# A change to a kernel

A Trainium2 kernel in raw Bass. Each change is traced through the code before it is run; then its result is given, and at the end why.

## The inputs

From the reference program:

~~~python
kernel_name = 'mk_adj_preln_d1_adj_r2_3d62bc'
_drawn_inputs = setup_inputs
def setup_inputs(seed: int=0):
    np.random.seed(seed)
    _w = jnp.asarray
    def _rec_inputs():
        import jax
        import jax.numpy as jnp
        _gk = jax.random.key(seed)
        x = 7.22e-05 + 1 * jax.random.normal(jax.random.fold_in(_gk, 1), (64, 128, 128), jnp.float32)
        _a = jax.random.bernoulli(jax.random.fold_in(_gk, 2), 0.03125, (64, 128, 128))
        _a = jnp.logical_or(_a, jnp.swapaxes(_a, -1, -2))
        _a = jnp.logical_or(_a, jnp.eye(128, dtype=bool))
        _af = _a.astype(jnp.float32)
        adj = _af
        _nm = jnp.ones((64, 128), dtype=bool)
        nodemask = jnp.where(_nm, 1.0, 0.0).astype(jnp.float32)
        return (x, adj, nodemask)
    x, adj, nodemask = _rec_inputs()
    def _L0_gnn_setup():
        import jax, jax.numpy as jnp
        import numpy as np
        B, N, D, C, L = (64, 256, 128, 128, 5)
        EDGE_P = 0.02
        def _gru_cell(m, h, w_ih, w_hh, b_ih, b_hh):
            gi = m @ w_ih.T + b_ih
            gh = h @ w_hh.T + b_hh
            i_r, i_z, i_n = jnp.split(gi, 3, axis=-1)
            h_r, h_z, h_n = jnp.split(gh, 3, axis=-1)
            r = jax.nn.sigmoid(i_r + h_r)
            z = jax.nn.sigmoid(i_z + h_z)
            n = jnp.tanh(i_n + r * h_n)
            return (1.0 - z) * n + z * h
        key = jax.random.key(seed)
        ks = jax.random.split(key, 8)
        x = jax.random.normal(ks[0], (B, N, D), dtype=jnp.float32)
        adj = (jax.random.uniform(ks[1], (B, N, N)) < EDGE_P).astype(jnp.float32)
        mask = jnp.ones((B, N), dtype=jnp.float32)
        s = 1.0 / np.sqrt(C).astype(np.float32)
        weight = jax.random.uniform(ks[2], (L, C, C), minval=-s, maxval=s, dtype=jnp.float32)
        w_ih = jax.random.uniform(ks[3], (3 * C, C), minval=-s, maxval=s, dtype=jnp.float32)
        w_hh = jax.random.uniform(ks[4], (3 * C, C), minval=-s, maxval=s, dtype=jnp.float32)
        b_ih = jax.random.uniform(ks[5], (3 * C,), minval=-s, maxval=s, dtype=jnp.float32)
        b_hh = jax.random.uniform(ks[6], (3 * C,), minval=-s, maxval=s, dtype=jnp.float32)
        return dict(x=x, adj=adj, mask=mask, weight=weight, w_ih=w_ih, w_hh=w_hh, b_ih=b_ih, b_hh=b_hh)
    _L0_gnn_all = _L0_gnn_setup()
    _L0_gnn_in = {k: v for k, v in _L0_gnn_all.items() if k in ('weight', 'w_ih', 'w_hh', 'b_ih', 'b_hh')}
    del _L0_gnn_all
    return {'x': x, 'adj': adj, 'nodemask': nodemask, 'L0_gnn_weight': _L0_gnn_in['weight'], 'L0_gnn_w_ih': _L0_gnn_in['w_ih'], 'L0_gnn_w_hh': _L0_gnn_in['w_hh'], 'L0_gnn_b_ih': _L0_gnn_in['b_ih'], 'L0_gnn_b_hh': _L0_gnn_in['b_hh']}
def setup_inputs(seed=0):
    import zlib
    import numpy as np
    out = dict(_drawn_inputs(seed))
    spreads = {}
    factors = {}
    for name, (base, spread) in spreads.items():
        noise = np.random.default_rng([zlib.crc32(name.encode()), seed]).standard_normal(out[name].shape)
        drawn = base * np.exp(spread * noise) if base else spread * noise
        out[name] = jnp.asarray(drawn.astype(out[name].dtype))
    for name, factor in factors.items():
        out[name] = (out[name] * factor).astype(out[name].dtype)
    return out
~~~

## The kernel

This version passes the check below. Lines that stand in the diff are not repeated here, as marked.

~~~python
from contextlib import ExitStack
import concourse.bass as bass
from concourse import mybir
ALU = mybir.AluOpType
ACT = mybir.ActivationFunctionType
F32 = mybir.dt.float32
F32R = mybir.dt.float32r
F16 = mybir.dt.float16
P = 128
GRAPHS = 4
COLS = GRAPHS * P
SLOTS = 4
GATES = 3
EPS = 1e-5
NAT_SCALE = 2.0 ** 11
DMA = 16
FIRST, MIDDLE, LAST = range(3)
def gnn_kernel(nc, x, adj, mask, weight_t, w_ih_t, w_hh_t, b_ih, b_hh, out):
    B, L = x.shape[0], weight_t.shape[1]
    GROUPS = B // GRAPHS
    WAVES = GROUPS // SLOTS
# ... lines 22 to 27 stand in the diff
    out_g = out.rearrange("(g b) n d -> g n b d", b=GRAPHS)
    with ExitStack() as ctx:
        def sb(name, shape, dt=F32):
            return ctx.enter_context(nc.sbuf_tensor(name, shape, dt))
        def bank(name):
            return ctx.enter_context(nc.psum_tensor(name, [P, COLS], F32))
        def sem(name):
            return ctx.enter_context(nc.semaphore(name))
        wt = sb("wt", [P, L, P])
        wih = sb("wih", [P, GATES * P])
        whh = sb("whh", [P, GATES * P])
        whh_hl = sb("whh_hl", [P, V], F32R)
        v_all = sb("v_all", [P, L * V], F32R)
        v_cur = sb("v_cur", [P, V], F32R)
        bih = sb("bih", [P, GATES])
        bhh = sb("bhh", [P, GATES])
        bsum = sb("bsum", [P, GATES])
# ... lines 45 to 51 stand in the diff
        edges = [sb(f"edges{s}", [P, COLS], F16) for s in range(SLOTS)]
        hT = [sb(f"hT{s}", [P, COLS]) for s in range(SLOTS)]
        hT_hi = [sb(f"hT_hi{s}", [P, COLS], F32R) for s in range(SLOTS)]
        hT_lo = [sb(f"hT_lo{s}", [P, COLS], F32R) for s in range(SLOTS)]
        y = [sb(f"y{s}", [P, GRAPHS, P]) for s in range(SLOTS)]
        def pair(name, dt=F32):
            return [sb(f"{name}{i}", [P, COLS], dt) for i in range(2)]
# ... lines 59 to 71 stand in the diff
        ps_r = [bank("ps_r0"), bank("ps_r1")]
        ps_z, ps_hn, ps_in = bank("ps_z"), bank("ps_hn"), bank("ps_in")
        ps_v = [ps_in, ps_hn, ps_z, ps_r[1], ps_out]
        w_loaded, wih_loaded, whh_loaded, b_loaded = sem("w_loaded"), sem("wih_loaded"), sem("whh_loaded"), sem("b_loaded")
        x_loaded = [sem(f"x_loaded{s}") for s in range(SLOTS)]
        adj_loaded = [sem(f"adj_loaded{s}") for s in range(SLOTS)]
        res_loaded = [sem(f"res_loaded{s}") for s in range(SLOTS)]
        stored = [sem(f"stored{s}") for s in range(SLOTS)]
        zeroed, ident_ready, bias_ready = sem("zeroed"), sem("ident_ready"), sem("bias_ready")
        whh_hi_ready, whh_lo_ready = sem("whh_hi_ready"), sem("whh_lo_ready")
        v_done, v_hi_ready, v_lo_ready = sem("v_done"), sem("v_hi_ready"), sem("v_lo_ready")
        t_done, agg_done = sem("t_done"), sem("agg_done")
        r_done, z_done, hn_done, in_done = sem("r_done"), sem("z_done"), sem("hn_done"), sem("in_done")
        nat_hi_ready, nat_lo_ready = sem("nat_hi_ready"), sem("nat_lo_ready")
        agg_hi_ready, agg_lo_ready = sem("agg_hi_ready"), sem("agg_lo_ready")
        r_ready, z_ready, n_ready = sem("r_ready"), sem("z_ready"), sem("n_ready")
        rhn_ready, pre_n_ready = sem("rhn_ready"), sem("pre_n_ready")
        diff_ready, zdiff_ready, h_ready = sem("diff_ready"), sem("zdiff_ready"), sem("h_ready")
# ... lines 90 to 103 stand in the diff
            return w * ITEMS + layer * SLOTS + s
        def keeps(kind, s):
            return {FIRST: s >= 2, MIDDLE: True, LAST: s < 2}[kind]
        def kept(w, layer, s):
            return w * KEPT + layer * SLOTS + s
# ... lines 109 to 115 stand in the diff
                rest(w, True)
                body(FIRST, w + 1, 0, True, True)
            rest(WAVES - 1, False)
        def finished(kind, w, s, ago):
            if kind == LAST and s >= ago:
                return w, s - ago
            if kind == FIRST and s < ago and not (isinstance(w, int) and w == 0):
                return w - 1, s + SLOTS - ago
            return None
        def entering(kind, w, s, after, ahead):
            if kind == FIRST and s + ahead < SLOTS:
                return w, s + ahead
            if kind == LAST and after and 0 <= s + ahead - SLOTS < SLOTS:
                return w + 1, s + ahead - SLOTS
            return None
        def takes_x(kind, s, after):
            return (kind == FIRST and s < SLOTS - 1) or (kind == LAST and s == SLOTS - 1 and after)
        block = ctx.enter_context(nc.Block())
        @block.sync
# ... lines 135 to 141 stand in the diff
                    g = w * SLOTS + s
# ... lines 143 to 152 stand in the diff
                for s in range(SLOTS):
                    sp.wait_ge(y_ready, w * SLOTS + s + 1)
                    sp.dma_start(out_g[w * SLOTS + s], y[s][:, :, :]).then_inc(stored[s], DMA)
            for s in range(SLOTS):
                load(0, s)
            wave(0, False, True)
            with sp.Fori(1, WAVES - 1) as w:
                wave(w, True, True)
            wave(WAVES - 1, True, False)
            for s in range(SLOTS):
                sp.wait_ge(stored[s], WAVES * DMA)
        @block.tensor
        def _(pe):
            def aggregate(k, s):
                pe.wait_ge(nat_lo_ready, k + 1)
                for b in range(GRAPHS):
                    for part, nat in enumerate((nat_hi[s % 2], nat_lo[s % 2])):
                        last = nc.tensor.matmul(graph(ps_agg, b), graph(nat, b), graph(edges[s], b),
                                                start=(part == 0), stop=(part == 1))
                last.then_inc(agg_done, 1)
            def product(ps, gate, w_hl, hi, lo, start, stop):
                hi_cols, lo_cols = (slice(at, at + P) for at in (gate * P, (GATES + gate) * P))
                nc.tensor.matmul(ps[:, :], w_hl[:, hi_cols], hi[:, :], start=start, stop=False)
                nc.tensor.matmul(ps[:, :], w_hl[:, lo_cols], hi[:, :], start=False, stop=False)
                return nc.tensor.matmul(ps[:, :], w_hl[:, hi_cols], lo[:, :], start=False, stop=stop)
            def output(w, s, k_last):
                pe.wait_ge(h_ready, k_last + 1)
                if not (isinstance(w, int) and w == 0 and s == 0):
                    pe.wait_ge(y_ready, w * SLOTS + s)
                for b in range(GRAPHS):
                    last = nc.tensor.transpose(graph(ps_out, b), graph(hT[s], b), ident[:, :])
                last.then_inc(out_done, 1)
            def body(kind, w, layer, before, after):
# ... lines 186 to 197 stand in the diff
                        if kind == FIRST:
                            pe.wait_ge(h0T_hi_ready, w * SLOTS + s + 1)
                        for b in range(GRAPHS):
                            last = nc.tensor.transpose(graph(ps_t, b), graph(src, b), ident[:, :])
                        last.then_inc(t_done, 1)
                    if kind == FIRST:
                        pe.wait_ge(h0T_lo_ready, w * SLOTS + s + 1)
                        if not before and s == 0:
                            pe.wait_ge(whh_lo_ready, 1)
                            pe.wait_ge(v_lo_ready, L)
                    else:
                        pe.wait_ge(h_lo_ready, kept(w, layer - 1, s + 1))
                    if before or s >= 2:
                        pe.wait_ge(r_ready, k - 1)
                    product(ps_r[s % 2], 0, whh_hl, hT_hi[s], hT_lo[s], True, False)
                    if before or s >= 1:
                        pe.wait_ge(z_ready, k)
                    product(ps_z, 1, whh_hl, hT_hi[s], hT_lo[s], True, False)
                    if before or s >= 1:
                        pe.wait_ge(rhn_ready, k)
                    product(ps_hn, 2, whh_hl, hT_hi[s], hT_lo[s], True, True).then_inc(hn_done, 1)
                    if has_next:
                        if takes_x(kind, s, after):
                            gw, gs = entering(kind, w, s, after, 1)
                            pe.wait_ge(edges_ready, gw * SLOTS + gs + 1)
                        pe.wait_ge(agg_lo_ready, k + 1)
                        aggregate(k + 1, nxt)
                    else:
                        pe.wait_ge(agg_lo_ready, k + 1)
                    if s == 0:
                        pe.wait_ge(v_cur_ready, w * L + layer + 1)
                    ah, al = agg_hi[s % 2], agg_lo[s % 2]
                    product(ps_r[s % 2], 0, v_cur, ah, al, False, True).then_inc(r_done, 1)
                    product(ps_z, 1, v_cur, ah, al, False, True).then_inc(z_done, 1)
                    if before or s >= 1:
                        pe.wait_ge(pre_n_ready, k)
                    product(ps_in, 2, v_cur, ah, al, True, True).then_inc(in_done, 1)
                    group = finished(kind, w, s, 2)
                    if group:
                        output(*group, k - 2)
            def v_product(layer):
                nc.tensor.matmul(ps_v[layer][:, 0:GATES * P], wt[:, layer, :], wih[:, :],
                                 start=True, stop=True).then_inc(v_done, 1)
            pe.wait_ge(w_loaded, DMA)
# ... lines 242 to 250 stand in the diff
            pe.wait_ge(edges_ready, 1)
            aggregate(0, 0)
            v_product(L - 1)
            layers(pe, body)
            for s in (SLOTS - 2, SLOTS - 1):
# ... lines 256 to 279 stand in the diff
                    act.wait_ge(in_done, k - 1)
                nc.scalar.copy(agg_hi[s % 2][:, :], ps_agg[:, :]).then_inc(agg_hi_ready, 1)
            def tanh(k, s, free):
                act.wait_ge(pre_n_ready, k + 1)
                if free:
                    act.wait_ge(h_ready, k - 1)
                nc.scalar.activation(n_sb[s % 2][:, :], t_sb[s % 2][:, :], ACT.Tanh,
                                     bias=bih[:, 2:3]).then_inc(n_ready, 1)
            def body(kind, w, layer, before, after):
# ... lines 289 to 313 stand in the diff
                    if before or s >= 2:
                        act.wait_ge(rhn_ready, k - 1)
                    nc.scalar.activation(r_sb[s % 2][:, :], ps_r[s % 2][:, :], ACT.Sigmoid,
                                         bias=bsum[:, 0:1]).then_inc(r_ready, 1)
                    act.wait_ge(z_done, k + 1)
                    if before or s >= 2:
                        act.wait_ge(zdiff_ready, k - 1)
                    nc.scalar.activation(z_sb[s % 2][:, :], ps_z[:, :], ACT.Sigmoid,
                                         bias=bsum[:, 1:2]).then_inc(z_ready, 1)
            act.dma_start(wih[:, :], w_ih_t).then_inc(wih_loaded, DMA)
            act.dma_start(wt[:, :, :], weight_t).then_inc(w_loaded, DMA)
            act.dma_start(whh[:, :], w_hh_t).then_inc(whh_loaded, DMA)
            act.dma_start(bih[:, :], b_ih).then_inc(b_loaded, DMA)
            act.dma_start(bhh[:, :], b_hh).then_inc(b_loaded, DMA)
            act.wait_ge(zeroed, 1)
            nc.scalar.activation(table_out[:, :], table_in[:, :], ACT.Sigmoid)
# ... lines 330 to 347 stand in the diff
        @block.vector
        def _(dve):
            def edge_matrix(w, s):
                dve.wait_ge(adj_loaded[s], (w + 1) * DMA)
                if not (isinstance(w, int) and w == 0):
                    dve.wait_ge(agg_done, item(w - 1, L - 1, s) + 1)
# ... lines 354 to 388 stand in the diff
                if free:
                    dve.wait_ge(in_done, k - 1)
                nc.vector.tensor_tensor(agg_lo[s % 2][:, :], ps_agg[:, :], agg_hi[s % 2][:, :].bitcast(F32),
                                        ALU.subtract).then_inc(agg_lo_ready, 1)
            def pre_n(k, s):
                dve.wait_ge(in_done, k + 1)
                dve.wait_ge(rhn_ready, k + 1)
                nc.vector.tensor_tensor(t_sb[s % 2][:, :], ps_in[:, :], t_sb[s % 2][:, :],
                                        ALU.add).then_inc(pre_n_ready, 1)
            def zdiff(k, s):
                dve.wait_ge(diff_ready, k + 1)
                dve.wait_ge(z_ready, k + 1)
                nc.vector.tensor_tensor(d_sb[s % 2][:, :], z_sb[s % 2][:, :], d_sb[s % 2][:, :],
                                        ALU.mult).then_inc(zdiff_ready, 1)
            def output(w, s):
                g = w * SLOTS + s
                dve.wait_ge(out_done, g + 1)
                dve.wait_ge(res_loaded[s], (w + 1) * 2 * DMA)
                if not (isinstance(w, int) and w == 0):
                    dve.wait_ge(stored[s], w * DMA)
                for b in range(GRAPHS):
                    last = nc.vector.scalar_tensor_tensor(out=y[s][:, b, :], in0=graph(ps_out, b),
                                                          scalar=mask_s[s][:, b:b + 1], in1=x_res[s][:, b, :],
                                                          op0=ALU.mult, op1=ALU.add)
                last.then_inc(y_ready, 1)
            def body(kind, w, layer, before, after):
# ... lines 415 to 427 stand in the diff
                        nc.vector.tensor_copy(v_cur[:, :], v_all[:, bass.ds(layer * V, V)]).then_inc(v_cur_ready, 1)
# ... lines 429 to 446 stand in the diff
                        dve.wait_ge(n_ready, k - 1)
# ... lines 448 to 455 stand in the diff
                                               scalar=1 / NAT_SCALE, in1=v_part(layer, 0).bitcast(F32),
# ... lines 457 to 479 stand in the diff
            output(WAVES - 1, SLOTS - 2)
            zdiff(WAVES * ITEMS - 1, SLOTS - 1)
            output(WAVES - 1, SLOTS - 1)
        @block.gpsimd
# ... lines 484 to 490 stand in the diff
                nc.gpsimd.tensor_tensor(d_sb[s % 2][:, :], hT[s][:, :], n_sb[s % 2][:, :],
                                        ALU.subtract).then_inc(diff_ready, 1)
            def update(k, s):
                pool.wait_ge(zdiff_ready, k + 1)
                nc.gpsimd.tensor_tensor(hT[s][:, :], n_sb[s % 2][:, :], d_sb[s % 2][:, :],
                                        ALU.add).then_inc(h_ready, 1)
            def low(s):
                return nc.gpsimd.tensor_tensor(hT_lo[s][:, :], hT[s][:, :], hT_hi[s][:, :].bitcast(F32), ALU.subtract)
            def take_h0(w, s):
                pool.wait_ge(h0T_hi_ready, w * SLOTS + s + 1)
                low(s).then_inc(h0T_lo_ready, 1)
            def body(kind, w, layer, before, after):
                for s in range(SLOTS):
# ... lines 504 to 521 stand in the diff
            nc.gpsimd.affine_select(out=ident[:, :], in_=ident[:, :], compare_op=ALU.not_equal, fill=1.0, base=0,
                                    pattern=[[-1, P]], channel_multiplier=1).then_inc(ident_ready, 1)
# ... lines 524 to 533 stand in the diff
def kernel(x, adj, nodemask, L0_gnn_weight, L0_gnn_w_ih, L0_gnn_w_hh, L0_gnn_b_ih, L0_gnn_b_hh):
    import numpy as np
    import concourse.bacc as bacc
    from concourse.bass_utils import run_bass_kernel_spmd
    lay = np.ascontiguousarray
    x, adj, nodemask = np.asarray(x), np.asarray(adj), np.asarray(nodemask)
    weight, w_ih, w_hh = np.asarray(L0_gnn_weight), np.asarray(L0_gnn_w_ih), np.asarray(L0_gnn_w_hh)
    b_ih, b_hh = np.asarray(L0_gnn_b_ih), np.asarray(L0_gnn_b_hh)
    arrays = {
        "x": lay(x),
        "adj": lay(adj),
        "mask": lay(nodemask.reshape(-1, GRAPHS, P).transpose(0, 2, 1)),
        "weight_t": lay(weight.transpose(2, 0, 1)),
        "w_ih_t": lay(w_ih.T),
        "w_hh_t": lay(w_hh.T),
        "b_ih": lay(b_ih.reshape(GATES, P).T),
        "b_hh": lay(b_hh.reshape(GATES, P).T),
    }
    nc = bacc.Bacc("TRN2", target_bir_lowering=False, num_devices=1)
    args = [nc.dram_tensor(f"in_{n}", a.shape, mybir.dt.from_np(a.dtype), kind="ExternalInput").ap()
            for n, a in arrays.items()]
    out = nc.dram_tensor("out", x.shape, F32, kind="ExternalOutput").ap()
    gnn_kernel(nc, *args, out)
    r = run_bass_kernel_spmd(nc, [{f"in_{n}": a for n, a in arrays.items()}], core_ids=[0])
    return r.results[0]["out"]
~~~

## The check

Each version is built for the chip and then run in the instruction-level simulator with its race detector on. The run must end, and the outputs must be finite and agree with the reference within bounds. A version can fail by a data race, a semaphore race, a deadlock, NaN or inf, wrong values, a read of memory that it has not written, or a refusal by the build. The simulator fills memory that was never written with NaN and refuses most reads of bytes that still belong to an earlier tile.

## Change 1, to the kernel above

~~~diff
--- before.py
+++ after.py
@@ -22,6 +22,7 @@
     ITEMS = L * SLOTS
     V = 2 * GATES * P
     KEPT = (L - 1) * SLOTS
+    assert L - 1 == SLOTS
     assert x.shape[1] == P and x.shape[2] == P and GROUPS % SLOTS == 0 and L >= 3 and WAVES >= 2
     x_g = x.rearrange("(g b) n d -> g n b d", b=GRAPHS)
     adj_g = adj.rearrange("(g b) i j -> g i b j", b=GRAPHS)
@@ -45,7 +46,7 @@
         ident = sb("ident", [P, P])
         minus_half = sb("minus_half", [P, GRAPHS])
         table_in, table_out = sb("table_in", [P, 1]), sb("table_out", [P, 1])
-        x_in = [sb(f"x_in{s}", [P, GRAPHS, P]) for s in range(SLOTS)]
+        x_in = sb("x_in", [P, SLOTS * GRAPHS, P])
         x_res = [sb(f"x_res{s}", [P, GRAPHS, P]) for s in range(SLOTS)]
         mask_s = [sb(f"mask{s}", [P, GRAPHS]) for s in range(SLOTS)]
         adj_in = [sb(f"adj_in{s}", [P, COLS]) for s in range(SLOTS)]
@@ -59,13 +60,12 @@
         nat_hi, nat_lo = pair("nat_hi", F16), pair("nat_lo", F16)
         agg_hi, agg_lo = pair("agg_hi", F32R), pair("agg_lo", F32R)
         r_sb, z_sb, t_sb, n_sb, d_sb = pair("r"), pair("z"), pair("t"), pair("n"), pair("d")
-        h0 = pair("h0")
-        sums = [sb(f"sums{s}", [P, GRAPHS, 2]) for s in range(SLOTS)]
-        mean = [sb(f"mean{s}", [P, GRAPHS]) for s in range(SLOTS)]
-        rstd = [sb(f"rstd{s}", [P, GRAPHS]) for s in range(SLOTS)]
-        shift = [sb(f"shift{s}", [P, GRAPHS]) for s in range(SLOTS)]
+        normed = sb("normed", [P, SLOTS * COLS])
+        sums = sb("sums", [P, GRAPHS, 2])
+        mean = sb("mean", [P, GRAPHS])
+        rstd = sb("rstd", [P, GRAPHS])
         stats = sb("stats", [P, GRAPHS, 6])
-        var_eps = [sb(f"var_eps{s}", [P, GRAPHS]) for s in range(SLOTS)]
+        var_eps = sb("var_eps", [P, GRAPHS])
         var_part = sb("var_part", [P, GRAPHS])
         spread = sb("spread", [P, GRAPHS])
         ps_t, ps_agg, ps_out = bank("ps_t"), bank("ps_agg"), bank("ps_out")
@@ -90,14 +90,18 @@
         h_hi_ready, h_lo_ready = sem("h_hi_ready"), sem("h_lo_ready")
         v_cur_ready = sem("v_cur_ready")
         stats_ready, sums_ready, squares_ready = sem("stats_ready"), sem("sums_ready"), sem("squares_ready")
-        var_ready, rstd_ready, shift_ready = sem("var_ready"), sem("rstd_ready"), sem("shift_ready")
-        h0_ready, edges_ready = sem("h0_ready"), sem("edges_ready")
+        var_ready, rstd_ready = sem("var_ready"), sem("rstd_ready")
+        normed_ready, edges_ready = sem("normed_ready"), sem("edges_ready")
         h0T_hi_ready, h0T_lo_ready = sem("h0T_hi_ready"), sem("h0T_lo_ready")
         out_done, y_ready = sem("out_done"), sem("y_ready")
         def graph(t, b):
             return t[:, b * P:(b + 1) * P]
         def v_part(layer, part):
             return v_all[:, layer * V + part * V // 2:layer * V + (part + 1) * V // 2]
+        def x_slot(s):
+            return x_in[:, s * GRAPHS:(s + 1) * GRAPHS, :]
+        def normed_slot(s):
+            return normed[:, s * COLS:(s + 1) * COLS]
         def graphs(t):
             return t.rearrange("p (b c) -> p b c", b=GRAPHS)
         def item(w, layer, s):
@@ -109,7 +113,7 @@
         def layers(eng, body):
             def rest(w, after):
                 with eng.Fori(1, L - 1) as layer:
-                    body(MIDDLE, w, layer, True, True)
+                    body(MIDDLE, w, layer, True, after)
                 body(LAST, w, L - 1, True, after)
             body(FIRST, 0, 0, False, True)
             with eng.Fori(0, WAVES - 1) as w:
@@ -135,7 +139,7 @@
         def _(sp):
             def load(w, s):
                 g = w * SLOTS + s
-                sp.dma_start(x_in[s][:, :, :], x_g[g]).then_inc(x_loaded[s], DMA)
+                sp.dma_start(x_slot(s), x_g[g]).then_inc(x_loaded[s], DMA)
                 sp.dma_start(graphs(adj_in[s][:, :]), adj_g[g]).then_inc(adj_loaded[s], DMA)
             def wave(w, before, after):
                 for s in range(SLOTS):
@@ -143,10 +147,10 @@
                     if before:
                         sp.wait_ge(y_ready, (w - 1) * SLOTS + s + 1)
                     sp.wait_ge(x_loaded[s], (w + 1) * DMA)
-                    sp.dma_start(x_res[s][:, :, :], x_in[s][:, :, :]).then_inc(res_loaded[s], DMA)
+                    sp.dma_start(x_res[s][:, :, :], x_slot(s)).then_inc(res_loaded[s], DMA)
                     sp.dma_start(mask_s[s][:, :], mask[g]).then_inc(res_loaded[s], DMA)
                     if after:
-                        sp.wait_ge(h0_ready, w * SLOTS + s + 1)
+                        sp.wait_ge(normed_ready, w * SLOTS + s + 1)
                         sp.wait_ge(edges_ready, w * SLOTS + s + 1)
                         sp.wait_ge(res_loaded[s], (w + 1) * 2 * DMA)
                         load(w + 1, s)
@@ -186,12 +190,12 @@
                 for s in range(SLOTS):
                     k = item(w, layer, s)
                     nxt = (s + 1) % SLOTS
-                    has_next = after or s < SLOTS - 1
+                    has_next = after or kind != LAST or s < SLOTS - 1
                     if has_next:
                         if takes_x(kind, s, after):
                             gw, gs = entering(kind, w, s, after, 1)
-                            pe.wait_ge(h0_ready, gw * SLOTS + gs + 1)
-                        src = h0[nxt % 2] if takes_x(kind, s, after) else hT[nxt]
+                            pe.wait_ge(normed_ready, gw * SLOTS + gs + 1)
+                        src = normed_slot(nxt) if takes_x(kind, s, after) else hT[nxt]
                         if not takes_x(kind, s, after):
                             pe.wait_ge(h_ready, k - SLOTS + 2)
                         pe.wait_ge(nat_lo_ready, k + 1)
@@ -242,9 +246,9 @@
             pe.wait_ge(wih_loaded, DMA)
             v_product(0)
             pe.wait_ge(ident_ready, 1)
-            pe.wait_ge(h0_ready, 1)
+            pe.wait_ge(normed_ready, 1)
             for b in range(GRAPHS):
-                last = nc.tensor.transpose(graph(ps_t, b), graph(h0[0], b), ident[:, :])
+                last = nc.tensor.transpose(graph(ps_t, b), graph(normed, b), ident[:, :])
             last.then_inc(t_done, 1)
             for layer in range(1, L - 1):
                 v_product(layer)
@@ -256,24 +260,17 @@
                 output(WAVES - 1, s, item(WAVES - 1, L - 1, s))
         @block.scalar
         def _(act):
-            def relu(w, s):
-                g = w * SLOTS + s
-                act.wait_ge(shift_ready, g + 1)
-                if not (isinstance(w, int) and w == 0 and s < 2):
-                    act.wait_ge(h0T_hi_ready, g - 1)
-                    act.wait_ge(nat_lo_ready, item(w, 0, s) - 1 if s >= 2 else item(w - 1, 0, s + 2) + 1)
-                for b in range(GRAPHS):
-                    last = nc.scalar.activation(graph(h0[s % 2], b), x_in[s][:, b, :], ACT.Relu,
-                                                bias=shift[s][:, b:b + 1], scale=rstd[s][:, b:b + 1])
-                last.then_inc(h0_ready, 1)
-            def nat_high(k, s, src):
-                nc.scalar.mul(nat_hi[s % 2][:, :], src[:, :], NAT_SCALE).then_inc(nat_hi_ready, 1)
-            def take_h0(w, k, s):
+            def nat_high(k, s, src, function, scale):
+                nc.scalar.activation(nat_hi[s % 2][:, :], src, function, scale=scale).then_inc(nat_hi_ready, 1)
+            def take_x(w, k, s):
+                act.wait_ge(normed_ready, w * SLOTS + s + 1)
+                nat_high(k, s, normed_slot(s), ACT.Relu, 1.0)
                 act.wait_ge(t_done, k + 1)
                 if not (isinstance(w, int) and w == 0):
                     act.wait_ge(out_done, (w - 1) * SLOTS + s + 1)
-                nc.scalar.copy(hT[s][:, :], ps_t[:, :])
-                nc.scalar.copy(hT_hi[s][:, :], ps_t[:, :]).then_inc(h0T_hi_ready, 1)
+                nc.scalar.activation(hT[s][:, :], ps_t[:, :], ACT.Relu, scale=1 / NAT_SCALE)
+                nc.scalar.activation(hT_hi[s][:, :], ps_t[:, :], ACT.Relu,
+                                     scale=1 / NAT_SCALE).then_inc(h0T_hi_ready, 1)
             def agg_high(k, s, free):
                 act.wait_ge(agg_done, k + 1)
                 if free:
@@ -289,25 +286,20 @@
                 for s in range(SLOTS):
                     k = item(w, layer, s)
                     nxt, prv, ago2 = (s + 1) % SLOTS, (s - 1) % SLOTS, (s - 2) % SLOTS
-                    has_prev, has_next = before or s > 0, after or s < SLOTS - 1
+                    has_prev, has_next = before or s > 0, after or kind != LAST or s < SLOTS - 1
                     if has_next and takes_x(kind, s, after):
                         gw, gs = entering(kind, w, s, after, 1)
-                        act.wait_ge(h0_ready, gw * SLOTS + gs + 1)
                         act.wait_ge(agg_done, k)
-                        nat_high(k + 1, gs, h0[gs % 2])
-                        take_h0(gw, k + 1, gs)
+                        take_x(gw, k + 1, gs)
                     elif has_next:
                         act.wait_ge(t_done, k + 2)
                         act.wait_ge(agg_done, k)
-                        nat_high(k + 1, nxt, ps_t)
+                        nat_high(k + 1, nxt, ps_t[:, :], ACT.Copy, NAT_SCALE)
                     if has_prev:
                         tanh(k - 1, prv, before or s >= 3)
                     if keeps(kind, s):
                         act.wait_ge(h_ready, k - 1)
                         nc.scalar.copy(hT_hi[ago2][:, :], hT[ago2][:, :]).then_inc(h_hi_ready, 1)
-                    group = entering(kind, w, s, after, 2)
-                    if group:
-                        relu(*group)
                     if has_next:
                         agg_high(k + 1, nxt, has_prev)
                     act.wait_ge(r_done, k + 1)
@@ -330,18 +322,13 @@
             def v_high(layer):
                 act.wait_ge(v_done, layer + 1)
                 nc.scalar.mul(v_part(layer, 0), ps_v[layer][:, 0:GATES * P], 1 / NAT_SCALE).then_inc(v_hi_ready, 1)
-            relu(0, 0)
-            act.wait_ge(h0_ready, 1)
-            nat_high(0, 0, h0[0])
             act.wait_ge(whh_loaded, DMA)
             nc.scalar.copy(whh_hl[:, 0:V // 2], whh[:, :]).then_inc(whh_hi_ready, 1)
             v_high(0)
-            take_h0(0, 0, 0)
-            for layer in range(1, L - 1):
+            take_x(0, 0, 0)
+            agg_high(0, 0, False)
+            for layer in range(1, L):
                 v_high(layer)
-            agg_high(0, 0, False)
-            v_high(L - 1)
-            relu(0, 1)
             act.wait_ge(bias_ready, 1)
             layers(act, body)
             tanh(WAVES * ITEMS - 1, SLOTS - 1, True)
@@ -354,35 +341,42 @@
                 nc.vector.tensor_scalar(edges[s][:, :], adj_in[s][:, :], 0.0, None,
                                         ALU.not_equal).then_inc(edges_ready, 1)
             def statistics(w, s):
-                dve.wait_ge(x_loaded[s], (w + 1) * DMA)
+                for slot in (s,) if isinstance(s, int) else range(SLOTS):
+                    dve.wait_ge(x_loaded[slot], (w + 1) * DMA)
                 for b in range(GRAPHS):
-                    last = nc.vector.bn_stats(stats[:, b, :], x_in[s][:, b, :])
+                    last = nc.vector.bn_stats(stats[:, b, :], x_graph(s, b))
                 last.then_inc(stats_ready, 1)
             def norm_sums(w, s):
                 dve.wait_ge(stats_ready, w * SLOTS + s + 1)
-                nc.vector.tensor_tensor(sums[s][:, :, :], stats[:, :, 1:3], stats[:, :, 4:6], ALU.add)
+                nc.vector.tensor_tensor(sums[:, :, :], stats[:, :, 1:3], stats[:, :, 4:6], ALU.add)
                 nc.vector.tensor_tensor(spread[:, :], stats[:, :, 1], stats[:, :, 4],
                                         ALU.subtract).then_inc(sums_ready, 1)
             def norm_squares(w, s):
                 dve.wait_ge(sums_ready, w * SLOTS + s + 1)
-                nc.vector.tensor_scalar(mean[s][:, :], sums[s][:, :, 0], 0.5, None, ALU.mult)
-                nc.vector.tensor_scalar(var_part[:, :], sums[s][:, :, 1], 1.0 / P, EPS, ALU.mult, ALU.add)
-                nc.vector.scalar_tensor_tensor(out=spread[:, :], in0=spread[:, :], scalar=0.25, in1=spread[:, :],
+                nc.vector.tensor_scalar(mean[:, :], sums[:, :, 0], 0.5, None, ALU.mult)
+                nc.vector.tensor_scalar(var_part[:, :], sums[:, :, 1], 1 / P / NAT_SCALE ** 2, EPS / NAT_SCALE ** 2,
+                                        ALU.mult, ALU.add)
+                nc.vector.scalar_tensor_tensor(out=spread[:, :], in0=spread[:, :], scalar=0.25 / NAT_SCALE ** 2, in1=spread[:, :],
                                                op0=ALU.mult, op1=ALU.mult).then_inc(squares_ready, 1)
             def variance(w, s):
                 dve.wait_ge(squares_ready, w * SLOTS + s + 1)
-                nc.vector.tensor_tensor(var_eps[s][:, :], var_part[:, :], spread[:, :], ALU.add).then_inc(var_ready, 1)
-            def norm_shift(w, s):
+                nc.vector.tensor_tensor(var_eps[:, :], var_part[:, :], spread[:, :], ALU.add).then_inc(var_ready, 1)
+            def normalise(w, s):
                 dve.wait_ge(rstd_ready, w * SLOTS + s + 1)
-                nc.vector.scalar_tensor_tensor(out=shift[s][:, :], in0=mean[s][:, :], scalar=-1.0,
-                                               in1=rstd[s][:, :], op0=ALU.mult, op1=ALU.mult).then_inc(shift_ready, 1)
+                for b in range(GRAPHS):
+                    last = nc.vector.tensor_scalar(normed[:, bass.ds(s * COLS + b * P, P)], x_graph(s, b),
+                                                   mean[:, b:b + 1], rstd[:, b:b + 1], ALU.subtract, ALU.mult)
+                last.then_inc(normed_ready, 1)
+            def x_graph(s, b):
+                return x_flat[:, bass.ds(s * COLS + b * P, P)]
+            x_flat = x_in[:, :, :].rearrange("p g c -> p (g c)")
             def norm(w, s):
-                for step in (statistics, norm_sums, norm_squares, variance):
+                for step in (statistics, norm_sums, norm_squares, variance, normalise):
                     step(w, s)
-            def nat_low(k, s, src):
+            def nat_low(k, s, src, op, scalar):
                 dve.wait_ge(nat_hi_ready, k + 1)
-                nc.vector.scalar_tensor_tensor(out=nat_lo[s % 2][:, :], in0=src[:, :], scalar=NAT_SCALE,
-                                               in1=nat_hi[s % 2][:, :], op0=ALU.mult,
+                nc.vector.scalar_tensor_tensor(out=nat_lo[s % 2][:, :], in0=src, scalar=scalar,
+                                               in1=nat_hi[s % 2][:, :], op0=op,
                                                op1=ALU.subtract).then_inc(nat_lo_ready, 1)
             def agg_low(k, s, free):
                 dve.wait_ge(agg_hi_ready, k + 1)
@@ -415,13 +409,13 @@
                 for s in range(SLOTS):
                     k = item(w, layer, s)
                     nxt, prv = (s + 1) % SLOTS, (s - 1) % SLOTS
-                    has_prev, has_next = before or s > 0, after or s < SLOTS - 1
+                    has_prev, has_next = before or s > 0, after or kind != LAST or s < SLOTS - 1
                     if has_prev:
                         pre_n(k - 1, prv)
                     if takes_x(kind, s, after):
-                        nat_low(k + 1, nxt, h0[nxt % 2])
+                        nat_low(k + 1, nxt, normed_slot(nxt), ALU.max, 0.0)
                     elif has_next:
-                        nat_low(k + 1, nxt, ps_t)
+                        nat_low(k + 1, nxt, ps_t[:, :], ALU.mult, NAT_SCALE)
                     if s == 0:
                         if not before:
                             dve.wait_ge(v_lo_ready, L)
@@ -429,18 +423,24 @@
                     group = finished(kind, w, s, 3)
                     if group:
                         output(*group)
-                    for ahead, job in ((3, norm_shift), (2, edge_matrix), (4, statistics)):
-                        group = entering(kind, w, s, after, ahead)
-                        if group:
-                            job(*group)
+                    group = entering(kind, w, s, after, 2)
+                    if group:
+                        edge_matrix(*group)
+                    if not before and s < 2:
+                        norm(0, s + 2)
+                    if kind != FIRST and after and s == 1:
+                        normalise(w + 1, layer - 1)
+                    turn = kind != FIRST and after and s == 0
+                    if turn:
+                        statistics(w + 1, layer - 1)
                     if has_prev:
                         zdiff(k - 1, prv)
-                    if group:
-                        norm_sums(*group)
+                    if turn:
+                        norm_sums(w + 1, layer - 1)
                     if has_next:
                         agg_low(k + 1, nxt, has_prev)
-                    if group:
-                        norm_squares(*group)
+                    if turn:
+                        norm_squares(w + 1, layer - 1)
                     dve.wait_ge(r_ready, k + 1)
                     dve.wait_ge(hn_done, k + 1)
                     if before or s >= 2:
@@ -448,8 +448,8 @@
                     nc.vector.scalar_tensor_tensor(out=t_sb[s % 2][:, :], in0=ps_hn[:, :], scalar=bhh[:, 2:3],
                                                    in1=r_sb[s % 2][:, :], op0=ALU.add,
                                                    op1=ALU.mult).then_inc(rhn_ready, 1)
-                    if group:
-                        variance(*group)
+                    if turn:
+                        variance(w + 1, layer - 1)
             def v_low(layer):
                 dve.wait_ge(v_hi_ready, layer + 1)
                 nc.vector.scalar_tensor_tensor(out=v_part(layer, 1), in0=ps_v[layer][:, 0:GATES * P],
@@ -457,23 +457,18 @@
                                                op0=ALU.mult, op1=ALU.subtract).then_inc(v_lo_ready, 1)
             norm(0, 0)
             edge_matrix(0, 0)
-            norm_shift(0, 0)
-            norm(0, 1)
-            nat_low(0, 0, h0[0])
+            nat_low(0, 0, normed_slot(0), ALU.max, 0.0)
             dve.wait_ge(whh_hi_ready, 1)
             nc.vector.tensor_tensor(whh_hl[:, V // 2:V], whh[:, :], whh_hl[:, 0:V // 2].bitcast(F32),
                                     ALU.subtract).then_inc(whh_lo_ready, 1)
-            for layer in range(L - 1):
+            v_low(0)
+            norm(0, 1)
+            agg_low(0, 0, False)
+            edge_matrix(0, 1)
+            for layer in range(1, L):
                 v_low(layer)
-            agg_low(0, 0, False)
-            v_low(L - 1)
             dve.wait_ge(b_loaded, 2 * DMA)
             nc.vector.tensor_tensor(bsum[:, :], bih[:, :], bhh[:, :], ALU.add).then_inc(bias_ready, 1)
-            norm_shift(0, 1)
-            edge_matrix(0, 1)
-            norm(0, 2)
-            norm_shift(0, 2)
-            norm(0, 3)
             layers(dve, body)
             pre_n(WAVES * ITEMS - 1, SLOTS - 1)
             output(WAVES - 1, SLOTS - 3)
@@ -484,7 +479,7 @@
         def _(pool):
             def root(w, s):
                 pool.wait_ge(var_ready, w * SLOTS + s + 1)
-                nc.gpsimd.tensor_tensor(rstd[s][:, :], var_eps[s][:, :], minus_half[:, :],
+                nc.gpsimd.tensor_tensor(rstd[:, :], var_eps[:, :], minus_half[:, :],
                                         ALU.pow).then_inc(rstd_ready, 1)
             def difference(k, s):
                 pool.wait_ge(n_ready, k + 1)
@@ -504,18 +499,19 @@
                     k = item(w, layer, s)
                     prv = (s - 1) % SLOTS
                     has_prev = before or s > 0
+                    if not before and s < 2:
+                        root(0, s + 2)
                     if has_prev:
                         difference(k - 1, prv)
+                    if takes_x(kind, s, after):
+                        take_h0(*entering(kind, w, s, after, 1))
                     if keeps(kind, s):
                         pool.wait_ge(h_hi_ready, kept(w, layer, s) - 1)
                         low((s - 2) % SLOTS).then_inc(h_lo_ready, 1)
-                    if takes_x(kind, s, after):
-                        take_h0(*entering(kind, w, s, after, 1))
                     if has_prev:
                         update(k - 1, prv)
-                    group = entering(kind, w, s, after, 4)
-                    if group:
-                        root(*group)
+                    if kind != FIRST and after and s == 0:
+                        root(w + 1, layer - 1)
             nc.gpsimd.memset(table_in[:, :], 0.0).then_inc(zeroed, 1)
             nc.gpsimd.memset(ident[:, :], 0.0).then_inc(zeroed, 1)
             pool.wait_ge(zeroed, 2)
@@ -524,10 +520,8 @@
             nc.gpsimd.memset(minus_half[:, :], -0.5).then_inc(zeroed, 1)
             pool.wait_ge(zeroed, 3)
             root(0, 0)
+            take_h0(0, 0)
             root(0, 1)
-            take_h0(0, 0)
-            root(0, 2)
-            root(0, 3)
             layers(pool, body)
             difference(WAVES * ITEMS - 1, SLOTS - 1)
             update(WAVES * ITEMS - 1, SLOTS - 1)
~~~

### Trace

1. Hunks in order, with L=5, SLOTS=4, GROUPS=16, WAVES=4, ITEMS=20.
 - An assert `L - 1 == SLOTS` is added (5-1=4).
 - `x_in` becomes one tensor of 16 graphs per partition.
 - `h0`, `shift` and the per-slot statistics go. `normed` (4×512 fp32) and single `sums`, `mean`, `rstd`, `var_eps` replace them.
 - `shift_ready` goes, and `h0_ready` becomes `normed_ready`.
 - MIDDLE receives `after` instead of True.
 - SP addresses `x_slot(s)` and gates loads on `normed_ready`.
 - PE transposes `normed_slot`, unrelued and scaled.
 - ACT loses `relu`; `take_x` applies Relu to both copies.
 - DVE gains `normalise`, one slot per layer. The prelude is reordered.
 - Pool moves `take_h0` and `root`.

2. MIDDLE's `after`. In the last wave it is now False. PE, ACT and DVE use `after or kind != LAST or s < SLOTS - 1`, which stays True for MIDDLE. `entering` and `takes_x` read `after` only for LAST. Pool uses it only for `root`. No next item is lost; only the normalising work is skipped, and there is no wave 4.

3. Counts of `normed_ready`. The prelude runs `norm(0, 0)` and `norm(0, 1)`; the first body at s=0,1 runs `norm(0, 2)` and `norm(0, 3)`: total 4. In wave w, layers 1 to 4 normalise slots 0 to 3 of w+1, giving 4(w+1)+1 to 4(w+1)+4. The wait `w * SLOTS + s + 1` on `rstd_ready` with s=layer-1 gives 5 for w=0, layer 1, matching Pool's fifth `root(w + 1, layer - 1)`. In the last such wave (w=2, layer 4) it is 16. The counts agree.

4. Prelude: is there a cycle? DVE runs `norm(0, 0)` up to `variance`; Pool `root(0, 0)` supplies rstd 1; normed reaches 1. PE transposes after `normed_ready` 1. ACT does `whh_hi`, `v_high(0)` (v_done 1 precedes the transpose), then `take_x(0, 0, 0)`: nat_hi 1, t_done 1, h0T_hi 1. Pool's `take_h0(0, 0)` proceeds, then `root(0, 1)`. DVE's `nat_low` releases PE's `aggregate(0, 0)`. DVE then waits `v_hi_ready` 1 and rstd 2, both reachable. ACT's `agg_high` precedes `v_high(1)`, while PE has issued products 1 to 3 without waiting for ACT. `v_product(4)` follows the aggregate, so v_done reaches 5. No cycle.

5. First body. At s=0, Pool begins with `root(0, 2)`; DVE's `norm(0, 2)` supplies var 3 and receives rstd 3. At s=1, DVE's `nat_low(2)` needs nat_hi 3, for which ACT needs normed 3 from s=0. Pool reaches `root(0, 3)` after `take_h0(0, 1)`, which needs h0T_hi 2 from ACT's body 0: t_done 2 follows from normed 2 and nat_lo 1. `norm(0, 3)` then gives normed 4 before s=2 takes slot 3. PE's `aggregate(2)` in body 1 needs edges 3, made in DVE's s=0. Closed.

6. Does moving Pool's `take_h0` ahead of `low` and `update` close a ring? At FIRST s=2 Pool waits h0T_hi for slot 3. ACT's `take_x` comes at the head of the same body, before the `tanh(k - 1)` that Pool's preceding `difference` already waited for. So on ACT's stream it is already done. Its out_done for slot 3 comes from PE's FIRST s=1, needing `h_ready` of item k-3, updated in an earlier Pool body. No ring.

7. Load deadlock. In MIDDLE, `statistics(w + 1, layer - 1)` has a runtime slot, so it waits all four `x_loaded` at (w+2)*16. SP's `load(w+1, 3)` needs normed 4w+4 (wave w-1's LAST s=1, or the first body), edges 4w+4 (FIRST s=1), and `y_ready` 4(w-1)+4. That last output runs at FIRST s=2, since `finished` gives slot s+1 there. All lie before MIDDLE on DVE. SP's second loop in wave w-1 waits the same y values. For LAST the slot is the integer 3 and only `x_loaded[3]` is waited for.

8. Reuse of `x_in`. Loading slot s for w+1 overwrites bytes read by bn_stats, `normalise` and the residual DMA. SP waits `normed_ready` 4w+s+1, whose increment is on the last `normalise` instruction of a strict-FIFO engine, and `res_loaded` at its full count. ACT no longer reads `x_in`, so dropping its wait is harmless.

9. Reuse of `normed`. Slot 0 of w+1 is written at layer 1, s=1. Earlier readers are PE's transpose, ACT's `nat_high` and DVE's `nat_low` for wave w. DVE has since waited `nat_hi_ready` of later items; ACT raised those after `t_done` for later transposes, which PE completes in order. Slot 3 is read at FIRST s=2 and rewritten at LAST s=1. Ordered, with about three layers between.

10. Single statistics buffers. Pool reads `var_eps` and writes `rstd`. The next `variance` follows `normalise`, which waited `rstd_ready`. The next `root` waits `var_ready`, raised after the previous `normalise` on DVE's strict FIFO. `mean` is read in `normalise` before the next layer's `norm_squares`. RAW on one engine is covered: `mean` is finished before `squares_ready` is waited for, `stats` by `stats_ready`.

11. PSUM. For an x item only ACT reads `ps_t`. PE overwrites it after `h0T_hi_ready` in FIRST; at LAST s=3 the earlier content was read by `nat_low`, covered by `nat_lo_ready` k+1. `ps_v` banks are reused after `v_lo_ready` L. The Trainium skill states that two engines on one bank collide; `nat_low` waits `nat_hi_ready` and `agg_low` waits `agg_hi_ready`, so they take turns.

12. Values. Variance and EPS are divided by S²=2^22, so rstd carries S=2^11 and `normed` is S times the normalised row. `nat_hi` is Relu in fp16, at most about 11.3×2048=23170, below 65504. `nat_lo` is max(normed,0) minus `nat_hi`. `hT` is Relu of `ps_t` times 2^-11, exact scaling. Relu commutes with transposing and positive scaling.

13. Legality and space. `tensor_scalar` takes two fp32 `[P, 1]` scalars, the same dtype as required. Offsets from `bass.ds` run to 3*512+3*128+128=2048, inside the row; `v_all` is already read at a runtime offset. The net growth is about 4 KiB. `ACT.Copy` with an immediate scale is ScalarE's ordinary multiply.

14. Forecast: no fault met. The riskiest new access is `normalise` writing `normed` and reusing `x_in` at a runtime slot; the `nat_hi_ready` wait and SP's `normed_ready` wait close it. What remains is the builder's treatment of runtime offsets. A pass is expected.

Verdict before the run: it passes the check (chance of passing: 87 in 100).

### Result

The version passed the check.

## Why change 1 passed

A near version deadlocked:

~~~text
DeadlockException: Deadlock detected!
simulate(): machine quiescent with 23 timeline(s) still parked — deadlock:
  core 0 I-1500: parked on SemWait { wait: SyncWait { sync_type: semaphore, id: 154, ant_name: Some("normed_ready"), wait_mode: sem_ge_imm, wait_value: Some(4), wait_reg: None }, receive_overhead_ns: 8 }
  core 0 I-2104: parked on SemWait { wait: SyncWait { sync_type: semaphore, id: 153, ant_name: Some("rstd_ready"), wait_mode: sem_ge_imm, wait_value: Some(4), wait_reg: None }, receive_overhead_ns: 7 }
[cut]
~~~

From that version to this one:

~~~diff
--- before.py
+++ after.py
@@ -114,5 +114,5 @@
             def rest(w, after):
                 with eng.Fori(1, L - 1) as layer:
-                    body(MIDDLE, w, layer, True, True)
+                    body(MIDDLE, w, layer, True, after)
                 body(LAST, w, L - 1, True, after)
             body(FIRST, 0, 0, False, True)
@@ -191,5 +191,5 @@
                     k = item(w, layer, s)
                     nxt = (s + 1) % SLOTS
-                    has_next = after or s < SLOTS - 1
+                    has_next = after or kind != LAST or s < SLOTS - 1
                     if has_next:
                         if takes_x(kind, s, after):
@@ -287,5 +287,5 @@
                     k = item(w, layer, s)
                     nxt, prv, ago2 = (s + 1) % SLOTS, (s - 1) % SLOTS, (s - 2) % SLOTS
-                    has_prev, has_next = before or s > 0, after or s < SLOTS - 1
+                    has_prev, has_next = before or s > 0, after or kind != LAST or s < SLOTS - 1
                     if has_next and takes_x(kind, s, after):
                         gw, gs = entering(kind, w, s, after, 1)
@@ -410,5 +410,5 @@
                     k = item(w, layer, s)
                     nxt, prv = (s + 1) % SLOTS, (s - 1) % SLOTS
-                    has_prev, has_next = before or s > 0, after or s < SLOTS - 1
+                    has_prev, has_next = before or s > 0, after or kind != LAST or s < SLOTS - 1
                     if has_prev:
                         pre_n(k - 1, prv)
@@ -500,4 +500,6 @@
                     prv = (s - 1) % SLOTS
                     has_prev = before or s > 0
+                    if not before and s < 2:
+                        root(0, s + 2)
                     if has_prev:
                         difference(k - 1, prv)
@@ -511,6 +513,4 @@
                     if kind != FIRST and after and s == 0:
                         root(w + 1, layer - 1)
-                    if not before and s < 2:
-                        root(0, s + 2)
             nc.gpsimd.memset(table_in[:, :], 0.0).then_inc(zeroed, 1)
             nc.gpsimd.memset(ident[:, :], 0.0).then_inc(zeroed, 1)
~~~

The place most likely to break was Pool's order in the first body at s=1. DVE runs `norm(0, 3)`, whose `normalise` waits `rstd_ready` for 4, before `zdiff(0, 0)`. Pool's `update(0, 0)` waits `zdiff_ready` 1.

In this version `root(0, s + 2)` opens Pool's body. Root 4 then needs only `variance(0, 3)`, which DVE issues just before `normalise`, and `take_h0(0, 1)`, already served by ACT's first body. DVE gets its value and goes on to `zdiff`.

In the near version the same call closed the body, after `update(k - 1, prv)`. Pool waited for DVE's `zdiff(0, 0)` while DVE waited for Pool's `root(0, 3)`. The message shows that wait: I-2104 parked on `rstd_ready` with value 4. I-1500, on `normed_ready` 4, is a downstream waiter; which engine it belongs to is not printed. Pool's own parked wait is cut from the message; the printed order of the two queues makes the cycle certain. At s=0 no previous item exists, so `root(0, 2)` was safe in either place. The other hunks remove a second block, which this run did not reach: with True for MIDDLE in the last wave, DVE's `statistics(w + 1, layer - 1)` would wait for loads that SP never issues.

The rule comes from the code: each queue issues its waits in order. The kernel before the change issued all four roots ahead of `layers(pool, body)`.

On a chip. No chip run of this version is shown, and a pass in the simulator leaves that open.

The trace in hindsight. The forecast was right. Step 5 decided it: "Pool reaches `root(0, 3)` after `take_h0(0, 1)`", with no dependence on DVE's second body. It did not name the opposing wait, `update(0, 0)` on `zdiff_ready` 1, which makes a place ahead of `update` necessary, and step 14 ranked the reuse of `normed` and `x_in` as riskiest instead.

One equation is loose. Step 12 writes "11.3×2048=23170"; that product is about 23142, and 23170 is the square root of 128 times 2048; both are below 65504. Step 6 speaks of moving `take_h0` ahead of `low` and `update`; it already stood ahead of `update`, so only its order against `low` changed.

The pass settles, for the build and simulator, step 14's doubt about "the builder's treatment of runtime offsets".

To carry over. When a producer call moves from a prelude into a per-item body, check that it precedes every wait on that queue whose increment the consumer issues only after receiving the produced value, starting with the first trip that has a previous item.
